# Prologue rework: layernorm scale applied after the weight product, support split shared by VectorE and GpSimd, transposes and products pipelined through PSUM

A Trainium2 kernel in raw Bass, reviewed for correctness before it was run.

## The reference

~~~python
import numpy as np
import jax
import jax.numpy as jnp
def _softmax(x, axis=-1):
    return jax.nn.softmax(x, axis=axis)
def _gelu(x):
    return jax.nn.gelu(x, approximate=True)
def _silu(x):
    return jax.nn.silu(x)
def _sigmoid(x):
    return jax.nn.sigmoid(x)
def _layernorm(x, axis=-1, eps=1e-5):
    m = jnp.mean(x, axis=axis, keepdims=True)
    v = jnp.var(x, axis=axis, keepdims=True)
    return (x - m) / jnp.sqrt(v + eps)
def _scatter_add(tgt, idx, src, axis=0):
    return tgt.at[idx].add(src)
def _segment_sum(src, seg, n):
    return jax.ops.segment_sum(src, seg, n)
kernel_name = 'mk_adj_preln_d1_adj_64_278616'
def setup_inputs(seed: int = 0):
    np.random.seed(seed)
    _w = jnp.asarray
    def _rec_inputs():
        import jax
        import jax.numpy as jnp
        _gk = jax.random.key(seed)
        x = -9.806e-05 + 1 * jax.random.normal(jax.random.fold_in(_gk, 1), (4096, 64), jnp.float32)
        _a = jax.random.bernoulli(jax.random.fold_in(_gk, 2), 0.000976562, (4096, 4096))
        _af = _a.astype(jnp.float32)
        adj = _af
        return x, adj
    x, adj = _rec_inputs()
    def _L0_gnn_setup():
        import jax, jax.numpy as jnp
        import numpy as np
        N, D_IN, D_OUT = (8192, 64, 64)
        MAX_NEIGH = 100
        DECAY = 0.5
        key = jax.random.key(seed)
        k1, k2, k3, k4 = jax.random.split(key, 4)
        stdv = 1.0 / np.sqrt(D_OUT)
        inputs = {'input': jax.random.normal(k1, (N, D_IN), dtype=jnp.float32), 'adj': jax.random.randint(k2, (N, N), 0, 2).astype(jnp.float32), 'weight': jax.random.uniform(k3, (D_IN, D_OUT), minval=-stdv, maxval=stdv, dtype=jnp.float32), 'bias': jax.random.uniform(k4, (D_OUT,), minval=-stdv, maxval=stdv, dtype=jnp.float32)}
        return inputs
    _L0_gnn_all = _L0_gnn_setup()
    _L0_gnn_in = {k: v for k, v in _L0_gnn_all.items() if k in ('weight', 'bias', )}
    del _L0_gnn_all
    return {
        "x": x,
        "adj": adj,
        "L0_gnn_weight": _L0_gnn_in["weight"],
        "L0_gnn_bias": _L0_gnn_in["bias"],
    }
def reference(x, adj, L0_gnn_weight, L0_gnn_bias):
    import jax
    import jax.numpy as jnp
    def _L0_gnn_ref(input, adj, weight, bias):
        import jax, jax.numpy as jnp
        import numpy as np
        N, D_IN, D_OUT = (8192, 64, 64)
        MAX_NEIGH = 100
        DECAY = 0.5
        support = input @ weight
        mask = (adj != 0).astype(support.dtype)
        rank = jnp.cumsum(mask, axis=1)
        deg = rank[:, -1:]
        k = jnp.minimum(deg, float(MAX_NEIGH))
        pos = rank - (deg - k)
        w = mask * jnp.where(pos > 0, DECAY ** (k - pos), 0.0)
        out = w @ support + bias
        return out
    h = jnp.maximum(_layernorm(x, axis=-1), 0.0)
    x = x + _L0_gnn_ref(h, adj, L0_gnn_weight, L0_gnn_bias)
    return x
_drawn_inputs = setup_inputs
def setup_inputs(seed=0):
    import zlib
    import numpy as np
    out = dict(_drawn_inputs(seed))
    spreads = {}
    factors = {}
    for name, (base, spread) in spreads.items():
        noise = np.random.default_rng([zlib.crc32(name.encode()), seed]).standard_normal(out[name].shape)
        drawn = base * np.exp(spread * noise) if base else spread * noise
        out[name] = jnp.asarray(drawn.astype(out[name].dtype))
    for name, factor in factors.items():
        out[name] = (out[name] * factor).astype(out[name].dtype)
    return out
~~~

## The kernel before

This version passed the check below.

~~~python
from contextlib import ExitStack
import concourse.bass as bass
from concourse import mybir
from concourse.alu_op_type import AluOpType as ALU
P = 128
MAX_NEIGH = 100
EPS = 1e-5
PARTS = 3
def decayed_neighbour_layer(nc, x, adj, weight, bias, out):
    F32, BF16, I16 = mybir.dt.float32, mybir.dt.bfloat16, mybir.dt.int16
    ACT = mybir.ActivationFunctionType
    X = mybir.AxisListType.X
    N, D = x.shape
    TILES = 8
    GROUPS = 2
    GT = TILES // GROUPS
    GR = GT * P
    ROWS = TILES * P
    SUPERS = N // ROWS
    BC = P - 1
    BLOCKS = N // BC
    TAIL = N - BLOCKS * BC
    CB = 2
    BUFS = 4
    CHUNKS = BLOCKS // CB
    CW = TAIL + CB * BC
    LB = BUFS * CB
    LOOPS = BLOCKS // LB
    ALL = BLOCKS + 1
    STEPS = GROUPS * ALL
    W3 = PARTS * D
    ONE = 1 << 7
    FULL = MAX_NEIGH * ONE
    SHIFT = 127 - MAX_NEIGH
    XT = N // P
    SETS = [(b, min(8, ALL - b)) for b in range(0, ALL, 8)]
    assert TAIL == 32 and BLOCKS % LB == 0
    ctx = ExitStack()
    with ctx:
        def sb(name, shape, dt):
            return ctx.enter_context(nc.sbuf_tensor(name, shape, dt))
        def sem(name):
            return ctx.enter_context(nc.semaphore(name))
        adj_sb = sb("adj_sb", [P, BUFS, TILES, CW], F32)
        mask_t = sb("mask_t", [P, 2, ROWS], BF16)
        mask_tail = sb("mask_tail", [P, ROWS], BF16)
        wts = sb("wts", [P, 2, ROWS], BF16)
        wts_tail = sb("wts_tail", [P, ROWS], BF16)
        sp = sb("sp", [P, ALL, W3], BF16)
        xs = sb("xs", [P, ALL, D], F32)
        xb = sb("xb", [P, XT * D], F32)
        xc = sb("xc", [P, ALL, D], F32)
        h = sb("h", [P, ALL, D], F32)
        h_t = sb("h_t", [D, ALL, P], F32)
        sup = sb("sup", [P, ALL, D], F32)
        red = sb("red", [P, TILES, D], F32)
        out_sb = sb("out_sb", [P, XT * D], F32)
        stat = sb("stat", [P, 8, ALL], F32)
        bias_sb = sb("bias_sb", [P, D], F32)
        w_sb = sb("w_sb", [D, D], F32)
        ident = sb("ident", [P, P], F32)
        ident_h = sb("ident_h", [P, P], BF16)
        cnt_w = sb("cnt_w", [P, P], BF16)
        cnt_tail = sb("cnt_tail", [P, P], BF16)
        tr_ps = [ctx.enter_context(nc.psum_tensor(f"tr_ps{g}", [P, 1024], BF16)) for g in range(GROUPS)]
        cnt_ps = ctx.enter_context(nc.psum_tensor("cnt_ps", [P, GROUPS, 512], F32))
        acc_ps = ctx.enter_context(nc.psum_tensor("acc_ps", [P, TILES // 2, 512], F32))
        x_zeroed = sem("x_zeroed")
        x_landed = sem("x_landed")
        x_tail_landed = sem("x_tail_landed")
        small_landed = sem("small_landed")
        adj_landed = [sem(f"adj_landed{i}") for i in range(BUFS)]
        out_landed = sem("out_landed")
        const_step = sem("const_step")
        const_ready = sem("const_ready")
        norm_step = sem("norm_step")
        norm_act = sem("norm_act")
        h_transposed = sem("h_transposed")
        ht_ready = sem("ht_ready")
        sup_product = sem("sup_product")
        hi_ready = sem("hi_ready")
        parts_step = sem("parts_step")
        tr_done = sem("tr_done")
        mask_ready = sem("mask_ready")
        carry_ready = sem("carry_ready")
        counted = sem("counted")
        wts_ready = sem("wts_ready")
        product_done = sem("product_done")
        acc_read = sem("acc_read")
        out_ready = sem("out_ready")
        block = ctx.enter_context(nc.Block())
        @block.sync
        def _(sp_):
            by_block = x[TAIL:N, :].rearrange("(b p) d -> p b d", p=BC)
            for p0, p1 in ((0, 112), (112, BC)):
                sp_.dma_start(xs[1 + p0:1 + p1, 0:BLOCKS], by_block[p0:p1]).then_inc(x_landed, 16)
            sp_.wait_ge(x_zeroed, 2)
            sp_.dma_start(xs[0:TAIL, BLOCKS], x[0:TAIL, :]).then_inc(x_tail_landed, 16)
            with sp_.Fori(0, SUPERS) as s:
                row0 = sp_.snap(s * ROWS)
                for c in range(CHUNKS):
                    if c == BUFS - 1:
                        free = STEPS
                    else:
                        free = (STEPS if c >= BUFS else 0) + GROUPS * CB * ((c - BUFS) % CHUNKS + 1)
                    sp_.wait_ge(tr_done, s * STEPS + free)
                    sp_.nop(nofuse=True)
                    hi = N - c * CB * BC
                    lo = 0 if c == CHUNKS - 1 else hi - CB * BC - 1
                    rows = adj[bass.ds(row0, ROWS), lo:hi]
                    sp_.dma_start(adj_sb[:, c % BUFS, :, CW - (hi - lo):CW], rows.rearrange("(t p) c -> p t c", p=P)
                                  ).then_inc(adj_landed[c % BUFS], 16)
            sp_.wait_ge(adj_landed[0], 16 * SUPERS * CHUNKS // BUFS)
            sp_.sem_inc(adj_landed[0], 16)
        @block.gpsimd
        def _(pool):
            pool.memset(xs[:, BLOCKS], 0.0).then_inc(x_zeroed, 1)
            pool.memset(xs[0:1, 0:BLOCKS], 0.0).then_inc(x_zeroed, 1)
            pool.dma_start(w_sb[:], weight).then_inc(small_landed, 16)
            pool.dma_start(bias_sb[:], bias.rearrange("(a d) -> a d", a=1).broadcast_to([P, D])).then_inc(small_landed, 16)
            pool.dma_start(xb[:].rearrange("p (t d) -> p t d", d=D), x.rearrange("(t p) d -> p t d", p=P)
                           ).then_inc(small_landed, 16)
            steps = [0]
            def const(instruction):
                instruction.then_inc(const_step, 1)
                steps[0] += 1
                pool.wait_ge(const_step, steps[0])
            def diagonal(tile, op, fill, base=0):
                n = tile.shape[1]
                const(pool.affine_select(out=tile, in_=tile, compare_op=op, fill=fill, base=base,
                                         pattern=[[-1, n]], channel_multiplier=1))
            const(pool.memset(ident[:], 0.0))
            diagonal(ident[:], ALU.not_equal, 1.0)
            const(pool.memset(ident_h[:], 0.0))
            diagonal(ident_h[:], ALU.not_equal, 1.0)
            const(pool.memset(cnt_w[:], -float(ONE)))
            diagonal(cnt_w[:], ALU.is_gt, 0.0)
            diagonal(cnt_w[:], ALU.not_equal, float(FULL))
            const(pool.memset(cnt_w[0:1, :], -1.0))
            const(pool.memset(cnt_w[:, 0:1], float(ONE)))
            const(pool.memset(cnt_w[0:1, 0:1], 1.0))
            const(pool.memset(cnt_tail[:], -float(ONE)))
            diagonal(cnt_tail[:], ALU.is_gt, 0.0)
            diagonal(cnt_tail[:], ALU.not_equal, float(FULL))
            const(pool.memset(cnt_tail[TAIL:TAIL + 1, :], -1.0))
            const(pool.memset(cnt_tail[:, TAIL:P], 0.0))
            const(pool.memset(mask_tail[:], 0.0))
            pool.sem_inc(const_ready, 1)
            with pool.Fori(0, SUPERS) as s:
                row0, col0 = pool.snap(s * ROWS), pool.snap(s * (TILES * D))
                pool.wait_ge(out_ready, s + 2)
                pool.nop(nofuse=True)
                pool.dma_start(out[bass.ds(row0, ROWS), :].rearrange("(t p) d -> p t d", p=P),
                               out_sb[:, bass.ds(col0, TILES * D)].rearrange("p (t d) -> p t d", d=D)
                               ).then_inc(out_landed, 16)
            pool.wait_ge(out_landed, 16 * SUPERS)
        @block.scalar
        def _(act):
            act.wait_ge(norm_step, 3)
            act.activation(h[:], xc[:], ACT.Square).then_inc(norm_act, 1)
            act.wait_ge(norm_step, 5)
            act.activation(stat[:, 3], stat[:, 2], ACT.Sqrt).then_inc(norm_act, 1)
            done = 0
            for e, (b0, nb) in enumerate(SETS):
                for b in range(b0, b0 + nb, 4):
                    n = min(4, b0 + nb - b)
                    done += 1
                    act.wait_ge(h_transposed, done)
                    act.activation(h_t[:, b:b + n], acc_ps[0:D, (b - b0) // 4, 0:n * P].rearrange("p (t r) -> p t r", r=P),
                                   ACT.Relu).then_inc(ht_ready, 1)
                act.wait_ge(sup_product, e + 1)
                act.activation(sp[:, b0:b0 + nb, 0:D], acc_ps[:, 2 + e % 2, 0:nb * D].rearrange("p (b d) -> p b d", d=D),
                               ACT.Copy, scale=float(2 ** SHIFT)).then_inc(hi_ready, 1)
            with act.Fori(0, SUPERS) as s:
                def encode(n, t, dst):
                    for g in range(GROUPS):
                        act.wait_ge(counted, s * STEPS + n * GROUPS + g + 1)
                        cols = slice(g * GR, (g + 1) * GR)
                        act.activation(dst[:, cols].bitcast(I16), cnt_ps[0:dst.shape[0], g], ACT.Relu
                                       ).then_inc(wts_ready, 1)
                with act.Fori(0, LOOPS) as q:
                    for t in range(LB):
                        encode(q * LB + t, t, wts[:, t % 2])
                encode(BLOCKS, 0, wts_tail[:])
        @block.vector
        def _(dve):
            dve.sem_inc(mask_ready, GROUPS)
            dve.sem_inc(acc_read, TILES // 2)
            dve.sem_inc(out_ready, 1)
            def group(tile, g):
                return tile[:, g * GR:(g + 1) * GR]
            def masks(base, n, t, g):
                dve.wait_ge(tr_done, base + (STEPS + n * GROUPS + g + 1))
                dst, rows = (mask_tail, TAIL) if t is None else (mask_t[:, t % 2], P)
                dve.tensor_scalar(dst[0:rows, g * GR:(g + 1) * GR], tr_ps[g][0:rows, 0:GR], 0.0, None, ALU.not_equal
                                  ).then_inc(mask_ready, 1)
            def carry(base, n, t, g, tail=False):
                dve.wait_ge(mask_ready, base + ((n + 2) * GROUPS + g + 1))
                dve.wait_ge(wts_ready, base + (n * GROUPS + g + 1))
                dst = mask_tail[TAIL:TAIL + 1] if tail else mask_t[0:1, (t + 1) % 2]
                dve.tensor_scalar(dst[:, g * GR:(g + 1) * GR], wts[0:1, t % 2, g * GR:(g + 1) * GR].bitcast(I16),
                                  float(FULL), None, ALU.min).then_inc(carry_ready, 1)
            def no_carry(g):
                dve.memset(mask_t[0:1, 0, g * GR:(g + 1) * GR], 0.0).then_inc(carry_ready, 1)
            dve.wait_ge(x_landed, 32)
            dve.wait_ge(x_tail_landed, 16)
            dve.tensor_reduce(stat[:, 0], xs[:], X, ALU.add).then_inc(norm_step, 1)
            dve.wait_ge(norm_step, 1)
            dve.tensor_scalar(stat[:, 1], stat[:, 0], 1.0 / D, None, ALU.mult).then_inc(norm_step, 1)
            dve.wait_ge(norm_step, 2)
            dve.tensor_tensor(xc[:], xs[:], per_row(stat[:, 1], D), ALU.subtract).then_inc(norm_step, 1)
            dve.wait_ge(norm_act, 1)
            dve.tensor_reduce(stat[:, 0], h[:], X, ALU.add).then_inc(norm_step, 1)
            dve.wait_ge(norm_step, 4)
            dve.tensor_scalar(stat[:, 2], stat[:, 0], 1.0 / D, EPS, ALU.mult, ALU.add).then_inc(norm_step, 1)
            dve.wait_ge(norm_act, 2)
            dve.reciprocal(stat[:, 4], stat[:, 3]).then_inc(norm_step, 1)
            dve.wait_ge(norm_step, 6)
            dve.tensor_tensor(stat[:, 5], stat[:, 4], stat[:, 4], ALU.mult).then_inc(norm_step, 1)
            dve.wait_ge(norm_step, 7)
            dve.tensor_tensor(stat[:, 6], stat[:, 5], stat[:, 2], ALU.mult).then_inc(norm_step, 1)
            dve.wait_ge(norm_step, 8)
            dve.tensor_scalar(stat[:, 5], stat[:, 6], -0.5, 1.5, ALU.mult, ALU.add).then_inc(norm_step, 1)
            dve.wait_ge(norm_step, 9)
            dve.tensor_tensor(stat[:, 7], stat[:, 5], stat[:, 4], ALU.mult).then_inc(norm_step, 1)
            dve.wait_ge(norm_step, 10)
            dve.tensor_tensor(h[:], xc[:], per_row(stat[:, 7], D), ALU.mult).then_inc(norm_step, 1)
            for e, (b0, nb) in enumerate(SETS):
                blk = slice(b0, b0 + nb)
                dve.wait_ge(hi_ready, e + 1)
                dve.tensor_scalar(sup[:, blk], acc_ps[:, 2 + e % 2, 0:nb * D].rearrange("p (b d) -> p b d", d=D),
                                  float(2 ** SHIFT), None, ALU.mult).then_inc(parts_step, 1)
                dve.wait_ge(parts_step, 4 * e + 1)
                dve.tensor_tensor(sup[:, blk], sup[:, blk], sp[:, blk, 0:D], ALU.subtract).then_inc(parts_step, 1)
                dve.wait_ge(parts_step, 4 * e + 2)
                dve.tensor_copy(sp[:, blk, D:2 * D], sup[:, blk]).then_inc(parts_step, 1)
                dve.wait_ge(parts_step, 4 * e + 3)
                dve.tensor_tensor(sp[:, blk, 2 * D:W3], sup[:, blk], sp[:, blk, D:2 * D], ALU.subtract
                                  ).then_inc(parts_step, 1)
            dve.wait_ge(const_ready, 1)
            for t in range(2):
                for g in range(GROUPS):
                    masks(0, t, t, g)
            for g in range(GROUPS):
                dve.wait_ge(mask_ready, GROUPS + g + 1)
                no_carry(g)
            dve.wait_ge(small_landed, 48)
            x3 = xb[:].rearrange("p (t d) -> p t d", d=D)
            dve.tensor_tensor(x3, x3, bias_sb[:].unsqueeze(1).broadcast_to([P, XT, D]), ALU.add).then_inc(norm_step, 1)
            with dve.Fori(0, SUPERS) as s:
                base = s * STEPS
                with dve.Fori(0, LOOPS - 1) as q:
                    inner = base + q * (LB * GROUPS)
                    for t in range(LB):
                        for g in range(GROUPS):
                            carry(inner, t, t, g)
                            masks(inner, t + 2, t, g)
                for t in range(LB):
                    n = BLOCKS - LB + t
                    for g in range(GROUPS):
                        carry(base, n, t, g, tail=t == LB - 1)
                        if t < LB - 2:
                            masks(base, n + 2, t, g)
                        elif t == LB - 2:
                            masks(base, BLOCKS, None, g)
                        else:
                            masks(base, ALL, 0, g)
                for g in range(GROUPS):
                    dve.wait_ge(mask_ready, base + (STEPS + GROUPS + g + 1))
                    no_carry(g)
                for g in range(GROUPS):
                    masks(base, ALL + 1, 1, g)
                cols = bass.ds(dve.snap(s * (TILES * D)), TILES * D)
                dve.wait_ge(product_done, s + 1)
                dve.wait_ge(out_ready, s + 1)
                for a in range(TILES // 2):
                    dve.tensor_reduce(red[:, 2 * a:2 * a + 2],
                                      acc_ps[:, a, 0:2 * W3].rearrange("p (t k d) -> p t d k", t=2, d=D),
                                      X, ALU.add).then_inc(acc_read, 1)
                dve.wait_ge(acc_read, s * (TILES // 2) + TILES)
                dve.tensor_tensor(out_sb[:, cols], red[:].rearrange("p t d -> p (t d)"), xb[:, cols], ALU.add
                                  ).then_inc(out_ready, 1)
        @block.tensor
        def _(pe):
            pe.sem_inc(tr_done, STEPS)
            pe.wait_ge(norm_step, 11)
            pe.wait_ge(const_ready, 1)
            pe.wait_ge(small_landed, 48)
            evacuated = 0
            for e, (b0, nb) in enumerate(SETS):
                if e:
                    pe.wait_ge(ht_ready, evacuated)
                for b in range(b0, b0 + nb, 4):
                    n = min(4, b0 + nb - b)
                    for t in range(n):
                        src = h[:, BLOCKS - 1 - (b + t) if b + t < BLOCKS else BLOCKS]
                        last = pe.transpose(acc_ps[0:D, (b - b0) // 4, t * P:(t + 1) * P], src, ident[:])
                    last.then_inc(h_transposed, 1)
                    evacuated += 1
                pe.wait_ge(ht_ready, evacuated)
                if e >= 2:
                    pe.wait_ge(hi_ready, e - 1)
                    pe.wait_ge(parts_step, 4 * (e - 2) + 1)
                for t in range(nb):
                    last = pe.matmul(acc_ps[:, 2 + e % 2, t * D:(t + 1) * D], h_t[:, b0 + t], w_sb[:],
                                     start=True, stop=True)
                last.then_inc(sup_product, 1)
            def transpose(base, landed, n, t, g):
                if t is not None and t % CB == 0 and g == 0:
                    pe.wait_ge(adj_landed[t // CB], landed)
                pe.wait_ge(mask_ready, base + (n * GROUPS + g + 1))
                if t is None:
                    buf, col = BUFS - 1, 0
                else:
                    buf, col = t // CB, TAIL - 1 + (CB - 1 - t % CB) * BC
                for i in range(GT):
                    words = adj_sb[:, buf, g * GT + i, col:col + P].bitcast(BF16).rearrange("p (c h) -> p c h", h=2)
                    last = pe.transpose(tr_ps[g][:, i * P:(i + 1) * P], words[:, :, 1], ident_h[:])
                last.then_inc(tr_done, 1)
            def count(base, n, t, g):
                pe.wait_ge(carry_ready, base + (n * GROUPS + g + 1))
                if t is None:
                    mm = pe.matmul(cnt_ps[:, g], cnt_tail[:], mask_tail[:, g * GR:(g + 1) * GR],
                                   start=True, stop=True)
                else:
                    mm = pe.matmul(cnt_ps[:, g], cnt_w[:], mask_t[:, t % 2, g * GR:(g + 1) * GR],
                                   start=True, stop=True)
                mm.then_inc(counted, 1)
            def product(o, t, g, first=False):
                for i in range(g * GT, (g + 1) * GT):
                    if t is None:
                        lhs, rhs = wts_tail[:, i * P:(i + 1) * P], sp[:, o]
                    else:
                        lhs, rhs = wts[:, t % 2, i * P:(i + 1) * P], sp[:, o]
                    last = pe.matmul(acc_ps[:, i // 2, (i % 2) * W3:(i % 2 + 1) * W3], lhs, rhs,
                                     start=first and i % 2 == 0, stop=True, skip_group_check=True)
                return last
            for t in range(2):
                for g in range(GROUPS):
                    transpose(0, 16, t, t, g)
            pe.wait_ge(parts_step, 4 * len(SETS))
            with pe.Fori(0, SUPERS) as s:
                base = s * STEPS
                lands = s * (16 * CHUNKS // BUFS)
                for t in range(LB):
                    if t == 1:
                        pe.wait_ge(acc_read, s * (TILES // 2) + TILES // 2)
                    for g in range(GROUPS):
                        count(base, t, t, g)
                        if t:
                            product(t - 1, t - 1, g, first=t == 1)
                        transpose(base, lands + (16 if t + 2 < LB else 32), t + 2, (t + 2) % LB, g)
                with pe.Fori(1, LOOPS - 1) as q:
                    inner = base + q * (LB * GROUPS)
                    for t in range(LB):
                        for g in range(GROUPS):
                            count(inner, t, t, g)
                            product(q * LB + (t - 1), t - 1, g)
                            transpose(inner, lands + q * 16 + (16 if t + 2 < LB else 32), t + 2, (t + 2) % LB, g)
                for t in range(LB):
                    n = BLOCKS - LB + t
                    for g in range(GROUPS):
                        count(base, n, t, g)
                        product(n - 1, t - 1, g)
                        if t < LB - 2:
                            transpose(base, lands + 16 * LOOPS, n + 2, t + 2, g)
                        elif t == LB - 2:
                            transpose(base, None, BLOCKS, None, g)
                        else:
                            transpose(base, lands + 16 * (LOOPS + 1), ALL, 0, g)
                for g in range(GROUPS):
                    count(base, BLOCKS, None, g)
                    product(BLOCKS - 1, LB - 1, g)
                    transpose(base, None, ALL + 1, 1, g)
                for g in range(GROUPS):
                    pe.wait_ge(wts_ready, base + (STEPS - GROUPS + g + 1))
                    last = product(BLOCKS, None, g)
                last.then_inc(product_done, 1)
def per_row(ap, n):
    return ap.unsqueeze(2).broadcast_to([ap.shape[0], ap.shape[1], n])
_INS = ["x", "adj", "L0_gnn_weight", "L0_gnn_bias"]
def kernel(**inputs):
    import numpy as np
    import concourse.bacc as bacc
    from concourse.bass_utils import run_bass_kernel_spmd as run
    nc = bacc.Bacc("TRN2", target_bir_lowering=False, num_devices=1)
    arrays, args = {}, []
    for name in _INS:
        a = np.ascontiguousarray(inputs[name])
        arrays[f"in_{name}"] = a
        args.append(nc.dram_tensor(f"in_{name}", a.shape, mybir.dt.from_np(a.dtype), kind="ExternalInput").ap())
    args.append(nc.dram_tensor("out_x", inputs["x"].shape, mybir.dt.float32, kind="ExternalOutput").ap())
    decayed_neighbour_layer(nc, *args)
    return run(nc, [arrays], core_ids=[0]).results[0]["out_x"]
~~~

## The change

The reciprocal standard deviation is positive, so it commutes with ReLU and with the weight product. The centred rows `xc` can therefore be transposed and multiplied while VectorE is still computing the variance. The scale, with 2^SHIFT folded in, is applied to the finished support rows just before they are split into three bf16 parts. VectorE splits the first set, GpSimd splits the other four behind the main loop, and TensorE waits for each set only when it needs it.

~~~diff
--- before.py
+++ after.py
@@ -33,8 +33,9 @@
     FULL = MAX_NEIGH * ONE
     SHIFT = 127 - MAX_NEIGH
     XT = N // P
     SETS = [(b, min(8, ALL - b)) for b in range(0, ALL, 8)]
+    HALVES = [(b, min(4, ALL - b)) for b in range(0, ALL, 4)]
     assert TAIL == 32 and BLOCKS % LB == 0
     ctx = ExitStack()
     with ctx:
         def sb(name, shape, dt):
@@ -49,9 +50,9 @@
         sp = sb("sp", [P, ALL, W3], BF16)
         xs = sb("xs", [P, ALL, D], F32)
         xb = sb("xb", [P, XT * D], F32)
         xc = sb("xc", [P, ALL, D], F32)
-        h = sb("h", [P, ALL, D], F32)
+        sq = sb("sq", [P, ALL, D], F32)
         h_t = sb("h_t", [D, ALL, P], F32)
         sup = sb("sup", [P, ALL, D], F32)
         red = sb("red", [P, TILES, D], F32)
         out_sb = sb("out_sb", [P, XT * D], F32)
@@ -73,14 +74,16 @@
         out_landed = sem("out_landed")
         const_step = sem("const_step")
         const_ready = sem("const_ready")
         norm_step = sem("norm_step")
-        norm_act = sem("norm_act")
-        h_transposed = sem("h_transposed")
+        root_ready = sem("root_ready")
+        xc_transposed = sem("xc_transposed")
         ht_ready = sem("ht_ready")
         sup_product = sem("sup_product")
-        hi_ready = sem("hi_ready")
-        parts_step = sem("parts_step")
+        sup_ready = sem("sup_ready")
+        split_step = [sem("split_step0"), sem("split_step1")]
+        first_parts_ready = sem("first_parts_ready")
+        more_parts_ready = sem("more_parts_ready")
         tr_done = sem("tr_done")
         mask_ready = sem("mask_ready")
         carry_ready = sem("carry_ready")
         counted = sem("counted")
@@ -88,8 +91,21 @@
         product_done = sem("product_done")
         acc_read = sem("acc_read")
         out_ready = sem("out_ready")
         block = ctx.enter_context(nc.Block())
+        def split(eng, who, e, k):
+            step = split_step[who]
+            blk = slice(SETS[e][0], sum(SETS[e]))
+            eng.wait_ge(sup_ready, e + 1)
+            eng.tensor_tensor(sup[:, blk], sup[:, blk], per_row(stat[:, 7, blk], D), ALU.mult).then_inc(step, 1)
+            eng.wait_ge(step, 4 * k + 1)
+            eng.tensor_copy(sp[:, blk, 0:D], sup[:, blk]).then_inc(step, 1)
+            eng.wait_ge(step, 4 * k + 2)
+            eng.tensor_tensor(sup[:, blk], sup[:, blk], sp[:, blk, 0:D], ALU.subtract).then_inc(step, 1)
+            eng.wait_ge(step, 4 * k + 3)
+            eng.tensor_copy(sp[:, blk, D:2 * D], sup[:, blk]).then_inc(step, 1)
+            eng.wait_ge(step, 4 * k + 4)
+            return eng.tensor_tensor(sp[:, blk, 2 * D:W3], sup[:, blk], sp[:, blk, D:2 * D], ALU.subtract)
         @block.sync
         def _(sp_):
             by_block = x[TAIL:N, :].rearrange("(b p) d -> p b d", p=BC)
             for p0, p1 in ((0, 112), (112, BC)):
@@ -145,8 +161,11 @@
             const(pool.memset(cnt_tail[TAIL:TAIL + 1, :], -1.0))
             const(pool.memset(cnt_tail[:, TAIL:P], 0.0))
             const(pool.memset(mask_tail[:], 0.0))
             pool.sem_inc(const_ready, 1)
+            pool.wait_ge(norm_step, 11)
+            for e in range(1, len(SETS)):
+                split(pool, 1, e, e - 1).then_inc(more_parts_ready, 1)
             with pool.Fori(0, SUPERS) as s:
                 row0, col0 = pool.snap(s * ROWS), pool.snap(s * (TILES * D))
                 pool.wait_ge(out_ready, s + 2)
                 pool.nop(nofuse=True)
@@ -155,23 +174,23 @@
                                ).then_inc(out_landed, 16)
             pool.wait_ge(out_landed, 16 * SUPERS)
         @block.scalar
         def _(act):
-            act.wait_ge(norm_step, 3)
-            act.activation(h[:], xc[:], ACT.Square).then_inc(norm_act, 1)
-            act.wait_ge(norm_step, 5)
-            act.activation(stat[:, 3], stat[:, 2], ACT.Sqrt).then_inc(norm_act, 1)
-            done = 0
-            for e, (b0, nb) in enumerate(SETS):
-                for b in range(b0, b0 + nb, 4):
-                    n = min(4, b0 + nb - b)
-                    done += 1
-                    act.wait_ge(h_transposed, done)
-                    act.activation(h_t[:, b:b + n], acc_ps[0:D, (b - b0) // 4, 0:n * P].rearrange("p (t r) -> p t r", r=P),
-                                   ACT.Relu).then_inc(ht_ready, 1)
+            def bring(e):
+                b0, nb = SETS[e]
                 act.wait_ge(sup_product, e + 1)
-                act.activation(sp[:, b0:b0 + nb, 0:D], acc_ps[:, 2 + e % 2, 0:nb * D].rearrange("p (b d) -> p b d", d=D),
-                               ACT.Copy, scale=float(2 ** SHIFT)).then_inc(hi_ready, 1)
+                act.copy(sup[:, b0:b0 + nb], acc_ps[:, e % 4, 0:nb * D].rearrange("p (b d) -> p b d", d=D)
+                         ).then_inc(sup_ready, 1)
+            for i, (b, n) in enumerate(HALVES):
+                act.wait_ge(xc_transposed, i + 1)
+                act.activation(h_t[:, b:b + n], cnt_ps[0:D, i % 2, 0:n * P].rearrange("p (t r) -> p t r", r=P),
+                               ACT.Relu).then_inc(ht_ready, 1)
+                if i >= 2 and i % 2 == 0:
+                    bring(i // 2 - 1)
+                if i == 5:
+                    act.wait_ge(norm_step, 6)
+                    act.activation(stat[:, 3], stat[:, 2], ACT.Sqrt).then_inc(root_ready, 1)
+            bring(len(SETS) - 1)
             with act.Fori(0, SUPERS) as s:
                 def encode(n, t, dst):
                     for g in range(GROUPS):
                         act.wait_ge(counted, s * STEPS + n * GROUPS + g + 1)
@@ -208,36 +227,27 @@
             dve.wait_ge(norm_step, 1)
             dve.tensor_scalar(stat[:, 1], stat[:, 0], 1.0 / D, None, ALU.mult).then_inc(norm_step, 1)
             dve.wait_ge(norm_step, 2)
             dve.tensor_tensor(xc[:], xs[:], per_row(stat[:, 1], D), ALU.subtract).then_inc(norm_step, 1)
-            dve.wait_ge(norm_act, 1)
-            dve.tensor_reduce(stat[:, 0], h[:], X, ALU.add).then_inc(norm_step, 1)
+            dve.wait_ge(norm_step, 3)
+            dve.tensor_tensor(sq[:], xc[:], xc[:], ALU.mult).then_inc(norm_step, 1)
             dve.wait_ge(norm_step, 4)
+            dve.tensor_reduce(stat[:, 0], sq[:], X, ALU.add).then_inc(norm_step, 1)
+            dve.wait_ge(norm_step, 5)
             dve.tensor_scalar(stat[:, 2], stat[:, 0], 1.0 / D, EPS, ALU.mult, ALU.add).then_inc(norm_step, 1)
-            dve.wait_ge(norm_act, 2)
+            dve.wait_ge(root_ready, 1)
             dve.reciprocal(stat[:, 4], stat[:, 3]).then_inc(norm_step, 1)
-            dve.wait_ge(norm_step, 6)
+            dve.wait_ge(norm_step, 7)
             dve.tensor_tensor(stat[:, 5], stat[:, 4], stat[:, 4], ALU.mult).then_inc(norm_step, 1)
-            dve.wait_ge(norm_step, 7)
+            dve.wait_ge(norm_step, 8)
             dve.tensor_tensor(stat[:, 6], stat[:, 5], stat[:, 2], ALU.mult).then_inc(norm_step, 1)
-            dve.wait_ge(norm_step, 8)
-            dve.tensor_scalar(stat[:, 5], stat[:, 6], -0.5, 1.5, ALU.mult, ALU.add).then_inc(norm_step, 1)
             dve.wait_ge(norm_step, 9)
+            dve.tensor_scalar(stat[:, 5], stat[:, 6], -0.5 * 2 ** SHIFT, 1.5 * 2 ** SHIFT, ALU.mult, ALU.add
+                              ).then_inc(norm_step, 1)
+            dve.wait_ge(norm_step, 10)
             dve.tensor_tensor(stat[:, 7], stat[:, 5], stat[:, 4], ALU.mult).then_inc(norm_step, 1)
-            dve.wait_ge(norm_step, 10)
-            dve.tensor_tensor(h[:], xc[:], per_row(stat[:, 7], D), ALU.mult).then_inc(norm_step, 1)
-            for e, (b0, nb) in enumerate(SETS):
-                blk = slice(b0, b0 + nb)
-                dve.wait_ge(hi_ready, e + 1)
-                dve.tensor_scalar(sup[:, blk], acc_ps[:, 2 + e % 2, 0:nb * D].rearrange("p (b d) -> p b d", d=D),
-                                  float(2 ** SHIFT), None, ALU.mult).then_inc(parts_step, 1)
-                dve.wait_ge(parts_step, 4 * e + 1)
-                dve.tensor_tensor(sup[:, blk], sup[:, blk], sp[:, blk, 0:D], ALU.subtract).then_inc(parts_step, 1)
-                dve.wait_ge(parts_step, 4 * e + 2)
-                dve.tensor_copy(sp[:, blk, D:2 * D], sup[:, blk]).then_inc(parts_step, 1)
-                dve.wait_ge(parts_step, 4 * e + 3)
-                dve.tensor_tensor(sp[:, blk, 2 * D:W3], sup[:, blk], sp[:, blk, D:2 * D], ALU.subtract
-                                  ).then_inc(parts_step, 1)
+            dve.wait_ge(norm_step, 11)
+            split(dve, 0, 0, 0).then_inc(first_parts_ready, 1)
             dve.wait_ge(const_ready, 1)
             for t in range(2):
                 for g in range(GROUPS):
                     masks(0, t, t, g)
@@ -282,30 +292,31 @@
                                   ).then_inc(out_ready, 1)
         @block.tensor
         def _(pe):
             pe.sem_inc(tr_done, STEPS)
-            pe.wait_ge(norm_step, 11)
+            pe.wait_ge(norm_step, 3)
             pe.wait_ge(const_ready, 1)
             pe.wait_ge(small_landed, 48)
-            evacuated = 0
-            for e, (b0, nb) in enumerate(SETS):
-                if e:
-                    pe.wait_ge(ht_ready, evacuated)
-                for b in range(b0, b0 + nb, 4):
-                    n = min(4, b0 + nb - b)
+            for i in range(len(HALVES) + 1):
+                if i < len(HALVES):
+                    if i >= 2:
+                        pe.wait_ge(ht_ready, i - 1)
+                    b, n = HALVES[i]
                     for t in range(n):
-                        src = h[:, BLOCKS - 1 - (b + t) if b + t < BLOCKS else BLOCKS]
-                        last = pe.transpose(acc_ps[0:D, (b - b0) // 4, t * P:(t + 1) * P], src, ident[:])
-                    last.then_inc(h_transposed, 1)
-                    evacuated += 1
-                pe.wait_ge(ht_ready, evacuated)
-                if e >= 2:
-                    pe.wait_ge(hi_ready, e - 1)
-                    pe.wait_ge(parts_step, 4 * (e - 2) + 1)
-                for t in range(nb):
-                    last = pe.matmul(acc_ps[:, 2 + e % 2, t * D:(t + 1) * D], h_t[:, b0 + t], w_sb[:],
-                                     start=True, stop=True)
-                last.then_inc(sup_product, 1)
+                        src = xc[:, BLOCKS - 1 - (b + t) if b + t < BLOCKS else BLOCKS]
+                        last = pe.transpose(cnt_ps[0:D, i % 2, t * P:(t + 1) * P], src, ident[:])
+                    last.then_inc(xc_transposed, 1)
+                if i:
+                    b, n = HALVES[i - 1]
+                    e, b0 = (i - 1) // 2, SETS[(i - 1) // 2][0]
+                    pe.wait_ge(ht_ready, i)
+                    if e >= 4:
+                        pe.wait_ge(sup_ready, e - 3)
+                    for t in range(b, b + n):
+                        last = pe.matmul(acc_ps[:, e % 4, (t - b0) * D:(t - b0 + 1) * D], h_t[:, t], w_sb[:],
+                                         start=True, stop=True)
+                    if b + n == sum(SETS[e]):
+                        last.then_inc(sup_product, 1)
             def transpose(base, landed, n, t, g):
                 if t is not None and t % CB == 0 and g == 0:
                     pe.wait_ge(adj_landed[t // CB], landed)
                 pe.wait_ge(mask_ready, base + (n * GROUPS + g + 1))
@@ -337,9 +348,10 @@
                 return last
             for t in range(2):
                 for g in range(GROUPS):
                     transpose(0, 16, t, t, g)
-            pe.wait_ge(parts_step, 4 * len(SETS))
+            pe.wait_ge(first_parts_ready, 1)
+            pe.wait_ge(sup_ready, len(SETS))
             with pe.Fori(0, SUPERS) as s:
                 base = s * STEPS
                 lands = s * (16 * CHUNKS // BUFS)
                 for t in range(LB):
@@ -352,14 +364,18 @@
                         transpose(base, lands + (16 if t + 2 < LB else 32), t + 2, (t + 2) % LB, g)
                 with pe.Fori(1, LOOPS - 1) as q:
                     inner = base + q * (LB * GROUPS)
                     for t in range(LB):
+                        if t == 1:
+                            pe.wait_ge(more_parts_ready, q)
                         for g in range(GROUPS):
                             count(inner, t, t, g)
                             product(q * LB + (t - 1), t - 1, g)
                             transpose(inner, lands + q * 16 + (16 if t + 2 < LB else 32), t + 2, (t + 2) % LB, g)
                 for t in range(LB):
                     n = BLOCKS - LB + t
+                    if t == 1:
+                        pe.wait_ge(more_parts_ready, len(SETS) - 1)
                     for g in range(GROUPS):
                         count(base, n, t, g)
                         product(n - 1, t - 1, g)
                         if t < LB - 2:
~~~

## The check

The check is the build for the chip, then a run in the instruction-level simulator with its race detector on. The run must end, and the outputs must be finite and agree with the reference within bounds. The ways it can end:

A. it passes
B. a data race: two accesses to the same memory (SBUF, PSUM or DRAM) that nothing orders, a PSUM bank conflict among them
C. a semaphore race: a wait that different increments can meet, or an increment or clear that is not ordered with a wait and can change what the wait sees
D. deadlock or hang: instructions wait on each other for ever, whether the build finds the cycle, the simulator stops, or the run times out
E. NaN or inf turns up in an output or on the way
F. wrong values: finite, but they differ from the reference by more than the check allows
G. a read of memory that was never written or still holds another tile's data, or an access out of bounds
H. the build refuses the kernel: no space, an operand or instruction that the hardware rules do not allow, or a check of the builder such as low-precision accumulation
I. the chip stops the program with an error

## The review, before the run

Sizes: BLOCKS = 32, ALL = 33, five SETS (8, 8, 8, 8, 1), nine HALVES, SUPERS = 4, LOOPS = 4, LB = 8.

**Least trusted place: the index of the scale in `split`.** The statistics are in the natural block order of `xs`. `by_block` puts x row 32 + 127b + p at `xs[1+p, b]`, and `stat[:, 7, b]` is the scale for that block.

The support is in reversed order. TensorE transposes `xc[:, BLOCKS - 1 - (b + t) if b + t < BLOCKS else BLOCKS]`, so `h_t[:, j]` and `sup[:, j]` hold block 31 - j for j < 32. The main loop needs this: step 0 reads adjacency columns 3968..4095, whose last 127 are block 31.

`split` multiplies `sup[:, blk]` by `per_row(stat[:, 7, blk], D)`, with the same j on both sides. `sup[:, 0]`, holding block 31, therefore gets block 0's scale. No integer j satisfies 31 - j = j, so all 32 full blocks are scaled by another row's value. Only the tail, j = 32, is right. The old code scaled `xc` in natural order before the reversing transpose, so the question did not arise.

Size of the error: the sample variance of 64 normals varies by about 18 %, so 1/std varies by about 9 %, and the ratio of two independent ones by about 13 %. Support has a standard deviation near 0.41, and the decayed sum over about four neighbours is near 0.47. The output error is then about 0.06 rms against outputs of about 1.1, with single elements worse. A design that keeps three bf16 parts for near-fp32 accuracy suggests that bounds are far tighter than that.

No NaN or inf results. The padded rows have variance 0 and scale about 316·2^27, and partition 0 is padding in every full block, so it multiplies a zero product. The tail's padding is scaled by its own column.

**Semaphore counts.**
- Over the statistics `norm_step` runs 1 to 11, on VectorE alone. Variance plus eps is the sixth increment, matching ScalarE's wait of 6. The final scale is the eleventh, matching the waits before both splits.
- `split_step` has one semaphore per engine and four increments per split. The waits 4k+1 to 4k+4 match with k = 0 on VectorE and k = e-1 on GpSimd.
- `more_parts_ready` reaches 4. Pass q waits for q before product 8q. The last pass waits for 4 before product 24, covering sets 3 and 4. Product 8q-1 at t = 0 belongs to the previous set. Later supers find 4 already there.

**PSUM.**
- The transpose of half i goes to `cnt_ps` bank i%2 after `ht_ready >= i-1`, so half i-2 has been evacuated.
- Set e uses `acc_ps` bank e%4. Set 4 reuses bank 0 after `sup_ready >= 1`.
- The PSUM page of the Trainium skill makes overlapping accesses by two engines an error per bank and quadrant. Here ScalarE and TensorE are always in different banks, or ordered by a semaphore.
- The main loop starts after `sup_ready >= 5` and `ht_ready >= 9`, so both tensors are free. Repeated `start=True` in one bank is harmless, because each product is a single matmul.

**Progress.** ScalarE's `bring(i // 2 - 1)` needs the matmuls of half i-1, which TensorE issues right after transposing half i and seeing `ht_ready >= i`. ScalarE has already supplied that. The Sqrt at i = 5 needs only VectorE steps that do not depend on ScalarE. No cycle is found.

**SBUF hazards.** Sets of `sup` and `sp` are disjoint between VectorE and GpSimd. Each dependent operation inside a split waits for its predecessor, including GpSimd after GpSimd. `xc` is only read after step 3. `stat[:, 5]` is rewritten after its reader has finished.

**Build.** `sq` replaces `h` at the same size. GpSimd touches only SBUF, since ScalarE makes the PSUM copy. Operand shapes agree. `wait_ge(more_parts_ready, q)` uses a bare loop value, a small risk.

**Other numerics.** Folding 2^27 into the Newton step is exact scaling, and ReLU commutes with the positive scale when the rows match.

A 2 %, B 2 %, C 1 %, D 1 %, E 1 %, F 91 %, G 1 %, H 1 %, I 0 %.

Forecast: F

## The result

The version gave wrong values.

~~~text
output 0 (4096, 64): relative error 4.907e-02 (under 2e-2 is asked for); farthest at (934, 1): 1.8560000658035278 for 1.0734922885894775
~~~

## The repair

A later version passed the same check. Against the failing version:

~~~diff
--- before.py
+++ after.py
@@ -33,8 +33,8 @@
     FULL = MAX_NEIGH * ONE
     SHIFT = 127 - MAX_NEIGH
     XT = N // P
-    SETS = [(b, min(8, ALL - b)) for b in range(0, ALL, 8)]
-    HALVES = [(b, min(4, ALL - b)) for b in range(0, ALL, 4)]
+    SETS = [(b, LB) for b in range(BLOCKS - LB, -1, -LB)] + [(BLOCKS, 1)]
+    HALVES = [(b, LB // 2) for b in range(BLOCKS - LB // 2, -1, -LB // 2)] + [(BLOCKS, 1)]
     assert TAIL == 32 and BLOCKS % LB == 0
     ctx = ExitStack()
     with ctx:
@@ -73,7 +73,9 @@
         adj_landed = [sem(f"adj_landed{i}") for i in range(BUFS)]
         out_landed = sem("out_landed")
         const_step = sem("const_step")
+        ident_ready = sem("ident_ready")
         const_ready = sem("const_ready")
+        w_landed = sem("w_landed")
         norm_step = sem("norm_step")
         root_ready = sem("root_ready")
         xc_transposed = sem("xc_transposed")
@@ -132,10 +134,6 @@
         def _(pool):
             pool.memset(xs[:, BLOCKS], 0.0).then_inc(x_zeroed, 1)
             pool.memset(xs[0:1, 0:BLOCKS], 0.0).then_inc(x_zeroed, 1)
-            pool.dma_start(w_sb[:], weight).then_inc(small_landed, 16)
-            pool.dma_start(bias_sb[:], bias.rearrange("(a d) -> a d", a=1).broadcast_to([P, D])).then_inc(small_landed, 16)
-            pool.dma_start(xb[:].rearrange("p (t d) -> p t d", d=D), x.rearrange("(t p) d -> p t d", p=P)
-                           ).then_inc(small_landed, 16)
             steps = [0]
             def const(instruction):
                 instruction.then_inc(const_step, 1)
@@ -147,6 +145,7 @@
                                          pattern=[[-1, n]], channel_multiplier=1))
             const(pool.memset(ident[:], 0.0))
             diagonal(ident[:], ALU.not_equal, 1.0)
+            pool.sem_inc(ident_ready, 1)
             const(pool.memset(ident_h[:], 0.0))
             diagonal(ident_h[:], ALU.not_equal, 1.0)
             const(pool.memset(cnt_w[:], -float(ONE)))
@@ -175,6 +174,10 @@
             pool.wait_ge(out_landed, 16 * SUPERS)
         @block.scalar
         def _(act):
+            act.dma_start(w_sb[:], weight).then_inc(w_landed, 16)
+            act.dma_start(bias_sb[:], bias.rearrange("(a d) -> a d", a=1).broadcast_to([P, D])).then_inc(small_landed, 16)
+            act.dma_start(xb[:].rearrange("p (t d) -> p t d", d=D), x.rearrange("(t p) d -> p t d", p=P)
+                          ).then_inc(small_landed, 16)
             def bring(e):
                 b0, nb = SETS[e]
                 act.wait_ge(sup_product, e + 1)
@@ -254,7 +257,7 @@
             for g in range(GROUPS):
                 dve.wait_ge(mask_ready, GROUPS + g + 1)
                 no_carry(g)
-            dve.wait_ge(small_landed, 48)
+            dve.wait_ge(small_landed, 32)
             x3 = xb[:].rearrange("p (t d) -> p t d", d=D)
             dve.tensor_tensor(x3, x3, bias_sb[:].unsqueeze(1).broadcast_to([P, XT, D]), ALU.add).then_inc(norm_step, 1)
             with dve.Fori(0, SUPERS) as s:
@@ -294,16 +297,15 @@
         def _(pe):
             pe.sem_inc(tr_done, STEPS)
             pe.wait_ge(norm_step, 3)
-            pe.wait_ge(const_ready, 1)
-            pe.wait_ge(small_landed, 48)
+            pe.wait_ge(ident_ready, 1)
+            pe.wait_ge(w_landed, 16)
             for i in range(len(HALVES) + 1):
                 if i < len(HALVES):
                     if i >= 2:
                         pe.wait_ge(ht_ready, i - 1)
                     b, n = HALVES[i]
                     for t in range(n):
-                        src = xc[:, BLOCKS - 1 - (b + t) if b + t < BLOCKS else BLOCKS]
-                        last = pe.transpose(cnt_ps[0:D, i % 2, t * P:(t + 1) * P], src, ident[:])
+                        last = pe.transpose(cnt_ps[0:D, i % 2, t * P:(t + 1) * P], xc[:, b + t], ident[:])
                     last.then_inc(xc_transposed, 1)
                 if i:
                     b, n = HALVES[i - 1]
@@ -314,7 +316,7 @@
                     for t in range(b, b + n):
                         last = pe.matmul(acc_ps[:, e % 4, (t - b0) * D:(t - b0 + 1) * D], h_t[:, t], w_sb[:],
                                          start=True, stop=True)
-                    if b + n == sum(SETS[e]):
+                    if b == b0:
                         last.then_inc(sup_product, 1)
             def transpose(base, landed, n, t, g):
                 if t is not None and t % CB == 0 and g == 0:
@@ -337,15 +339,16 @@
                     mm = pe.matmul(cnt_ps[:, g], cnt_w[:], mask_t[:, t % 2, g * GR:(g + 1) * GR],
                                    start=True, stop=True)
                 mm.then_inc(counted, 1)
-            def product(o, t, g, first=False):
+            def product(b, t, g, first=False):
                 for i in range(g * GT, (g + 1) * GT):
                     if t is None:
-                        lhs, rhs = wts_tail[:, i * P:(i + 1) * P], sp[:, o]
+                        lhs, rhs = wts_tail[:, i * P:(i + 1) * P], sp[:, b]
                     else:
-                        lhs, rhs = wts[:, t % 2, i * P:(i + 1) * P], sp[:, o]
+                        lhs, rhs = wts[:, t % 2, i * P:(i + 1) * P], sp[:, b]
                     last = pe.matmul(acc_ps[:, i // 2, (i % 2) * W3:(i % 2 + 1) * W3], lhs, rhs,
                                      start=first and i % 2 == 0, stop=True, skip_group_check=True)
                 return last
+            pe.wait_ge(const_ready, 1)
             for t in range(2):
                 for g in range(GROUPS):
                     transpose(0, 16, t, t, g)
@@ -360,7 +363,7 @@
                     for g in range(GROUPS):
                         count(base, t, t, g)
                         if t:
-                            product(t - 1, t - 1, g, first=t == 1)
+                            product(BLOCKS - t, t - 1, g, first=t == 1)
                         transpose(base, lands + (16 if t + 2 < LB else 32), t + 2, (t + 2) % LB, g)
                 with pe.Fori(1, LOOPS - 1) as q:
                     inner = base + q * (LB * GROUPS)
@@ -369,7 +372,7 @@
                             pe.wait_ge(more_parts_ready, q)
                         for g in range(GROUPS):
                             count(inner, t, t, g)
-                            product(q * LB + (t - 1), t - 1, g)
+                            product((BLOCKS - t) - q * LB, t - 1, g)
                             transpose(inner, lands + q * 16 + (16 if t + 2 < LB else 32), t + 2, (t + 2) % LB, g)
                 for t in range(LB):
                     n = BLOCKS - LB + t
@@ -377,7 +380,7 @@
                         pe.wait_ge(more_parts_ready, len(SETS) - 1)
                     for g in range(GROUPS):
                         count(base, n, t, g)
-                        product(n - 1, t - 1, g)
+                        product(BLOCKS - n, t - 1, g)
                         if t < LB - 2:
                             transpose(base, lands + 16 * LOOPS, n + 2, t + 2, g)
                         elif t == LB - 2:
@@ -386,7 +389,7 @@
                             transpose(base, lands + 16 * (LOOPS + 1), ALL, 0, g)
                 for g in range(GROUPS):
                     count(base, BLOCKS, None, g)
-                    product(BLOCKS - 1, LB - 1, g)
+                    product(0, LB - 1, g)
                     transpose(base, None, ALL + 1, 1, g)
                 for g in range(GROUPS):
                     pe.wait_ge(wts_ready, base + (STEPS - GROUPS + g + 1))
~~~

## Which parts matter

Each of these was run through the same check:

- only the part of the repair at lines 36 to 77 (from `SETS = [(b, min(8, ALL - b)) for b in range(0, ALL, 8)]`) of the failing version: failed with a data race ("PsumBankConflict: PSUM bank conflict (core 0): Activation READ(acc_ps) and the earlier PE WRITE(acc_ps) both use PSUM bank 4, partitions 0-31, and nothing orders them: the earlier instruction is PE instruction #18 and engine Activation is only synchronized with PE instructions through #16. Two engines may not access one 2048-byte PSUM bank within the same 32-partition quadrant at the same time, reads included and whether or not their bytes overlap (here partitions 0-127 on PE and 0-127 on Activation): the bank is one single-ported RAM per partition and t")
- only the part of the repair at lines 305 to 345 (from `src = xc[:, BLOCKS - 1 - (b + t) if b + t < BLOCKS else BLOCKS]`) of the failing version: failed with a data race ("PsumBankConflict: PSUM bank conflict (core 0): Activation READ(acc_ps) and the earlier PE WRITE(acc_ps) both use PSUM bank 4, partitions 0-31, and nothing orders them: the earlier instruction is PE instruction #18 and engine Activation is only synchronized with PE instructions through #16. Two engines may not access one 2048-byte PSUM bank within the same 32-partition quadrant at the same time, reads included and whether or not their bytes overlap (here partitions 0-127 on PE and 0-127 on Activation): the bank is one single-ported RAM per partition and t")
- only the part of the repair at lines 349 to 363 (from `for t in range(2):`) of the failing version: read memory that it had not written, or went out of bounds ("RuntimeError: Attempt to read data for sbuf tensor sp (id: 11) accessed memory that's partially uninitialized")
- only the part of the repair at lines 372 to 389 (from `product(q * LB + (t - 1), t - 1, g)`) of the failing version: failed with a data race ("RaceCondition: Single-core race (core 0) / READ(sp) without proper synchronization with prior op WRITE(sp) which is Pool instruction #38, but this READ is only synchronized with Pool instructions through #26. / Prior Instruction I-285 :  PL TensorCopy wait:S[split_step1]>=9 out=[dt.bfloat16@sp_set+4608:[[6336, 128], [192, 8], [1, 64]]] in=[dt.float32@sup_set+1536:[[2112, 128], [1, 512]]]  update:S[split_step1]++1")
- the repair without its part at lines 135 to 178 (from `pool.dma_start(w_sb[:], weight).then_inc(small_landed, 16)`) of the failing version: deadlocked ("DeadlockException: Deadlock detected! / simulate(): machine quiescent with 22 timeline(s) still parked — deadlock: /   core 0 I-106: parked on SemWait { wait: SyncWait { sync_type: semaphore, id: 123, ant_name: Some("tr_done"), wait_mode: sem_ge_reg, wait_value: None, wait_reg: Some("SP_tmp_103") }, receive_overhead_ns: 0 }")
- the repair without its part at lines 257 to 298 (from `dve.wait_ge(small_landed, 48)`) of the failing version: deadlocked ("DeadlockException: Deadlock detected! / simulate(): machine quiescent with 57 timeline(s) still parked — deadlock: /   core 0 I-106: parked on SemWait { wait: SyncWait { sync_type: semaphore, id: 123, ant_name: Some("tr_done"), wait_mode: sem_ge_reg, wait_value: None, wait_reg: Some("SP_tmp_103") }, receive_overhead_ns: 0 }")

## Why

**The fault.** `split` scales the support by the wrong rows. `stat[:, 7, b]` is indexed in the natural block order of `xs`, because `by_block` loads block b into `xs[:, b]` and every statistic keeps that index. TensorE then reverses the blocks as it transposes:

`src = xc[:, BLOCKS - 1 - (b + t) if b + t < BLOCKS else BLOCKS]`

So `h_t[:, j]`, and from it `sup[:, j]`, hold block 31 - j for j < 32. `split` puts the same slice on both sides:

`eng.tensor_tensor(sup[:, blk], sup[:, blk], per_row(stat[:, 7, blk], D), ALU.mult)`

`sup[:, 0]` is block 31 and is multiplied by block 0's scale. No whole j equals 31 - j, so all 32 full blocks are wrong. Only the tail, index 32 on both sides, is right. The earlier kernel multiplied `xc` by the scale before the reversal, so both operands were in natural order.

**The size.** The inverse deviation of 64 normal values varies by about 9 %, and the ratio of two independent ones by about 13 %. Taking the neighbours' terms as independent, their sum has an rms near 0.47 and the output near 1.1, which gives roughly 0.06 / 1.1, or 5.5 %. The tool reports 4.907e-02 where under 2e-2 is asked. Nothing shown traces the element (934, 1) to its neighbours.

**What removes it.** The repair keeps the support in natural order and reverses the visits instead.
- The transpose reads `xc[:, b + t]`, so `sup[:, j]` is block j and `stat[:, 7, j]` is its scale. This line is the cure.
- The products must then name blocks: `product(BLOCKS - t, t - 1, g, first=t == 1)`, `product((BLOCKS - t) - q * LB, t - 1, g)`, `product(BLOCKS - n, t - 1, g)` and `product(0, LB - 1, g)`.
- `SETS` and `HALVES` run downwards, so that blocks 31 to 24, used first, are split first. `if b == b0:` marks the half that now ends a set.

It is a real cure: the operands are realigned and no bound is loosened.

**Runs of parts.** None of the four parts tried alone passes.
- Lines 36 to 77 alone raise `sup_product` after the first half of set 0, since 28 + 4 = 32. Lines 305 to 345 alone do so because 0 == 0. Either way ScalarE may read the first bank of `acc_ps` (PSUM bank 4, if banks follow declaration order) while TensorE writes the second half.
- Lines 349 to 363 alone read `sp` from index 31 downwards when only indices 0 to 7 are waited for.
- Lines 372 to 389 alone race with a GpSimd copy at offset 4608 = 24 · 192, that is, indices 24 to 31 of `sp`. Among the new indices only q = 1, t = 0 reaches that range: 32 - 8 = 24.

These failures show that the reordering lines depend on each other. They hide whether the scale is right in each partial version.

**Unrelated lines.** `ident_ready`, `w_landed`, the loads moved to ScalarE's queue and the moved `const_ready` wait change which queue issues the loads and when parts of the prologue may start; they leave the index of the scale alone. Leaving out one side of that change deadlocks. Without lines 135 to 178 nothing raises `ident_ready` or `w_landed`. Without lines 257 to 298 the waits for 48 see only 32. Each deadlock is a broken pair, not a sign of the original fault.

**Not settled.** The reordering without the load changes was not run. Indexing the scale in reversed order inside `split` is a smaller repair by the code, also not run.

## On a chip

The fault would do the same harm on a chip: every full block would be scaled by another block's values, giving finite wrong output and no error. This rests on the code's indexing, which involves no timing; no chip run is shown.

## The review in hindsight

The review was right on both the letter and the cause. The deciding step was to write down the order of each operand of the multiply: `stat` natural, `sup` reversed by the transpose's source index. It then asked whether any j satisfies 31 - j = j. Its estimate, 0.06 rms on outputs near 1.1, is about 5.5 % and close to the reported 4.907e-02.

One inference was loose. It argued from the three bf16 parts that the bounds are "far tighter than that". The bound turned out to be 2e-2, so the error was about two and a half times the bound. The verdict held because the estimate itself lies above 2e-2, not because of that argument.

Its findings of no deadlock and no bank conflict agree with the run, which reached the output comparison.

## What to carry to other kernels

When a per-row factor is moved past a step that permutes or transposes data, write out the index order of both operands at the new place. Commuting algebraically is not enough, and matching shapes will not reveal the mismatch. When a storage order is then changed, move everything that depends on it together: the visit order, the test that signals a finished set and every consumer's index. The partial reorderings run here failed with a bank conflict, an uninitialised read or a race.
